# A change to a kernel

A Trainium2 kernel in raw Bass. Each change is traced through the code before it is run; then its result is given, and at the end why.

## The inputs

From the reference program:

~~~python
kernel_name = 'mk_flamingo_gated_d4_seqx_r8_67a261'
~~~

The reference program's inputs, by name, type and shape:

~~~text
x: float32 [8, 128, 128]
ctx_1024: float32 [8, 128, 128]
fside_BxSxS2_0: float32 [8, 128, 128]
mask_BxSxS2_ik1: int32 [8, 128, 128]
g_xattn: float32 [4]
g_ffn: float32 [4]
L0_xattn_igate_w: float32 [8, 384]
L0_xattn_igate_b: float32 [8]
L0_xattn_fgate_w: float32 [8, 384]
L0_xattn_fgate_b: float32 [8]
L0_xattn_ln_scale: float32 [128]
L0_ffn_Wr: float32 [8, 128]
L0_ffn_br: float32 [8]
L0_ffn_W1: float32 [8, 512, 128]
L0_ffn_b1: float32 [8, 512]
L0_ffn_W2: float32 [8, 128, 512]
L0_ffn_b2: float32 [8, 128]
L1_xattn_wq_w: float32 [128, 128]
L1_xattn_wq_b: float32 [128]
L1_xattn_wk_w: float32 [128, 128]
L1_xattn_wk_b: float32 [128]
L1_xattn_wv_w: float32 [128, 128]
L1_xattn_wv_b: float32 [128]
L1_xattn_dense_w: float32 [128, 128]
L1_xattn_dense_b: float32 [128]
L1_ffn_packed_weight: int32 [4096]
L1_ffn_weight_scale: float32 [1]
L1_ffn_bias: float32 [128]
L2_xattn_wq_k: float32 [128, 128]
L2_xattn_wq_b: float32 [128]
L2_xattn_wk_k: float32 [128, 128]
L2_xattn_wk_b: float32 [128]
L2_xattn_wv_k: float32 [128, 128]
L2_xattn_wv_b: float32 [128]
L2_xattn_wo_k: float32 [128, 128]
L2_xattn_wo_b: float32 [128]
L2_ffn_gate_w: float32 [64, 128]
L2_ffn_w_gate: float32 [64, 96, 128]
L2_ffn_w_up: float32 [64, 96, 128]
L2_ffn_w_down: float32 [64, 128, 96]
L3_xattn_wq: float32 [128, 128]
L3_xattn_wk: float32 [128, 128]
L3_xattn_wv: float32 [128, 128]
L3_xattn_wo: float32 [128, 128]
L3_xattn_rel_bias: float32 [32, 16]
L3_ffn_router_w: float32 [128, 8]
L3_ffn_gate_w: float32 [8, 128, 128]
L3_ffn_up_w: float32 [8, 128, 128]
L3_ffn_down_w: float32 [8, 128, 128]
L3_ffn_shared_gate_w: float32 [128, 256]
L3_ffn_shared_up_w: float32 [128, 256]
L3_ffn_shared_down_w: float32 [256, 128]
~~~

## The kernel

This version passes the check below. Parts that the changes do not touch are left out, as marked.

~~~python
from contextlib import ExitStack
import numpy as np
import concourse.bass as bass
from concourse import mybir
NB, S, D = 8, 128, 128
TOK = NB * S
HALF = TOK // 2
F0, E0 = 512, 8
F2, E2, K2 = 96, 64, 8
F3, E3 = 128, 8
H0, DH0 = 8, 16
NH, DH = 16, 8
CH0 = E0 * F0 // 128
CH2 = E2 * F2 // 128
CH3R = E3 * F3 // 128
CH3 = CH3R + 2
# ... lines 17 to 27 left out
def gated_mix_program(nc, t, out):
    fp32, fp16, bf16 = mybir.dt.float32, mybir.dt.float16, mybir.dt.bfloat16
# ... lines 30 to 32 left out
    with ctx:
# ... lines 34 to 36 left out
        def sem(name):
            if name not in sems:
                sems[name] = ctx.enter_context(nc.semaphore(name))
            return sems[name]
# ... lines 41 to 46 left out
        X = sb("X", [128, NB, D])
        XN = sb("XN", [128, NB, D])
        XH, XL = sb("XH", [128, NB, S], fp16), sb("XL", [128, NB, S], fp16)
        CF = sb("CF", [128, NB, S])
        CHI, CLO = sb("CHI", [128, NB, S], fp16), sb("CLO", [128, NB, S], fp16)
        WF = sb("WF", [128, W_ALL])
        WH, WL = sb("WH", [128, W_ALL], fp16), sb("WL", [128, W_ALL], fp16)
        BF = sb("BF", [4, D])
        BH, BL = sb("BH", [4, D], fp16), sb("BL", [4, D], fp16)
        BR = sb("BR", [128, E0])
        EYE, EYEH = sb("EYE", [128, 128]), sb("EYEH", [128, 128], fp16)
        JMC = sb("JMC", [128, 2])
        FLIP = sb("FLIP", [128, 128], fp16)
        G = sb("G", [128, 8])
        GF = sb("GF", [128, 8])
        LNS = sb("LNS", [128, D])
        LSG = sb("LSG", [128, D])
        FB1 = sb("FB1", [128, D])
        FB1G = sb("FB1G", [128, D])
# ... lines 66 to 70 left out
        B2F, B2H, B2L = sb("B2F", [E0, D]), sb("B2H", [E0, D], fp16), sb("B2L", [E0, D], fp16)
        GPT = sb("GPT", [128, NB, S])
        NMA, NMB = sb("NMA", [128, NB, S], fp16), sb("NMB", [128, NB, S], fp16)
        DGH, DGL = sb("DGH", [128, 128], fp16), sb("DGL", [128, 128], fp16)
        IOTA = sb("IOTA", [128, 8])
        CW = sb("CW", [128, NB, 128], fp16)
        CT = sb("CT", [128, TOK], fp16)
        WRH, WRL = sb("WRH", [128, 8, 128], fp16), sb("WRL", [128, 8, 128], fp16)
# ... lines 79 to 82 left out
        MB = sb("MB", [128, 2, 4, 128], fp16)
        MF = sb("MF", [128, 3, NH])
        QX = sb("QX", [128, 2, 4, S], fp16)
        REC = sb("REC", [128, 128])
        AT = sb("AT", [128, 2, S])
        ATH, ATL = sb("ATH", [128, 2, S], fp16), sb("ATL", [128, 2, S], fp16)
# ... lines 89 to 91 left out
        UF, DF = sb("UF", [128, 2, 256]), sb("DF", [128, 2, 128])
        UH, UL = sb("UH", [128, 2, 256], fp16), sb("UL", [128, 2, 256], fp16)
        DNH, DNL = sb("DNH", [128, 2, 128], fp16), sb("DNL", [128, 2, 128], fp16)
        SEL = sb("SEL", [128, 2, 128], fp16)
        SELE = sb("SELE", [128, E0, 128], fp16)
        PS = ctx.enter_context(nc.psum_tensor("PS", [128, 8 * 512], fp32))
        def bank(i, n=1):
            return PS[:, 512 * i:512 * (i + n)]
# ... lines 100 to 104 left out
        TLO = piece(6144, 2048, fp16).rearrange("p (e n) -> p e n", e=4)
        KU, QU = (piece(at, 4 * TOK, fp16).rearrange("p (g b s) -> p g b s", g=4, b=NB) for at in (8192, 10240))
        TBF = (piece(2048, 2048), piece(4096, 2048))
        TBH, TBL = (piece(at, 4096, fp16).rearrange("p (i n) -> p i n", i=2) for at in (12288, 14336))
        WG = piece(13440, 384).rearrange("p (c n) -> p c n", c=3)
        WGH, WGL = (piece(at, 256, fp16).rearrange("p (c g v n) -> p c g v n", c=2, g=2, v=2) for at in (13824, 13952))
        IG, FG, EG, LF, CS, AG, MG, NG = (piece(4352 + 128 * i, 128) for i in range(8))
        AGT, ENT = piece(5376, 128), piece(5504, 128)
        MGH, MT = piece(5632, 128, fp16), piece(5696, 128, fp16)
        MGL = piece(5760, 128, fp16)
# ... lines 115 to 118 left out
        SELC = sb("SELC", [128, NB * H0], fp16)
# ... lines 120 to 123 left out
        QSH, QSL = (piece(at, 2 * TOK, fp16).rearrange("p (j b s) -> p j b s", j=2, b=NB) for at in (5952, 6976))
# ... lines 125 to 132 left out
        LG, LE, LM, LK = (piece(at, NB * E2).rearrange("p (b e) -> p b e", b=NB) for at in (6144, 6656, 7168, 7680))
        M8 = sb("M8", [128, NB, 8])
        I8 = sb("I8", [128, NB, 8], u32)
        I8F = sb("I8F", [128, NB, 2])
        ZS = sb("ZS", [128, 4, NB])
        SG, TG, HF = (piece(at, 1024).rearrange("p (i n) -> p i n", i=2) for at in (1024, 2048, 3072))
        HHI, HLO = (piece(at, 2048, fp16).rearrange("p (u i n) -> p u i n", u=2, i=2) for at in (4096, 5120))
# ... lines 140 to 142 left out
        WB = [piece(at, 1024) for at in (8192, 9216)]
        SG1 = (SG, TG)
# ... lines 145 to 147 left out
        WT = sb("WT", [128, 128], fp16)
        WSC = sb("WSC", [128, 1])
        AMX = sb("AMX", [128, 4, NB])
        XS = piece(7168, NB * D).rearrange("p (b d) -> p b d", b=NB)
        XQ = piece(16384, NB * D, fp16).rearrange("p (b d) -> p b d", b=NB)
        XQT = sb("XQT", [128, NB, D], fp16)
# ... lines 154 to 157 left out
        def settled(eng, name):
            eng.sem_inc(sem("settled_" + name), 1)
# ... lines 160 to 187 left out
        def pool_zeros(pool, b):
            if b < 4:
                pool.memset(V32[:, 2 * b:2 * b + 2], 0.0).then_inc(sem("consts32"), 1)
            else:
                pool.memset((MB, CW, WRH, WRL)[b - 4][:], 0.0).then_inc(sem(("consts32", "consts", "consts_wr", "consts_wr")[b - 4]), 1)
        def context_act(act):
            act.wait_ge(sem("ld_ctxt"), 16)
            for i in range(2):
                h = slice(4 * i, 4 * i + 4)
                act.activation(CHI[:, h, :], CF[:, h, :], ACT.Copy).then_inc(sem("c_high"), 1)
        def values_act(act):
            act.wait_ge(sem("ld_ctok"), 16)
            act.wait_ge(sem("ones_vp"), 1)
            act.activation(VP.rearrange("p b h d -> p (b h) d")[:, :, 0:DH0],
                           CTOK.rearrange("p (n d) -> p n d", d=DH0), ACT.Copy).then_inc(sem("v_in"), 1)
# ... lines 203 to 227 left out
        def late_dve(dve, k):
# ... lines 229 to 238 left out
            if k == 1:
                dve.tensor_copy(WH[:, 812:W_ALL], WF[:, 812:W_ALL]).then_inc(sem("w_high"), 1)
                dve.wait_ge(sem("w_high"), 2)
                for wq in WQ:
                    dve.tensor_scalar(WH[:, wq], WF[:, wq], DH ** -0.5, None, ALU.mult).then_inc(sem("w_high"), 1)
            if k == 2:
                dve.wait_ge(sem("ld_late"), 16 * len(LATE))
                dve.wait_ge(sem("ld_late"), 16 * len(LATE))
                for a in range(2):
                    dve.tensor_scalar(BQK[:, a, 0, :], BQK[:, a, 0, :], DH ** -0.5, None, ALU.mult).then_inc(sem("scaled"), 1)
                dve.wait_ge(sem("scaled"), 2)
                for i in range(2):
                    dve.tensor_scalar(LOB[:, :, i, :], BQK[:, :, i, :], LOM[:, i:i + 1], None, ALU.mult).then_inc(sem("lob"), 1)
            if k == 3:
                dve.tensor_scalar(DGH[:], EYE[:], MASK_HI, None, ALU.mult).then_inc(sem("eyes"), 1)
                dve.tensor_scalar(DGL[:], EYE[:], MASK_LO, None, ALU.mult).then_inc(sem("eyes"), 1)
                dve.wait_ge(sem("ld_late"), 16 * len(LATE))
                dve.tensor_scalar(FB1G[:], FB1[:], G[:, 5:6], None, ALU.mult).then_inc(sem("fb1_gained"), 1)
            if k in (4, 5):
                dve.wait_ge(sem("ld_late"), 16 * len(LATE))
                dve.tensor_scalar((NMA, NMB)[k - 4][:].rearrange("p b s -> p (b s)"), MI[:, k - 4, :], -MASK_UNIT, MASK_UNIT,
                                  ALU.mult, ALU.add).then_inc(sem("eyes"), 1)
# ... lines 261 to 264 left out
            if k == 6:
                unpack_dve(dve)
                dve.wait_ge(sem("w_low"), 4)
                for wq in WQ:
                    dve.scalar_tensor_tensor(WL[:, wq], WF[:, wq], DH ** -0.5, WH[:, wq], ALU.mult, ALU.subtract)\
# ... lines 270 to 276 left out
        def ln_mean(dve, k, b, s):
            dve.wait_ge(sem("ln_stat"), NB * k + b + 1)
            if not (isinstance(b, int) and s == b):
# ... lines 280 to 286 left out
        def ln_apply(eng, k, b, s, to, src=X):
            eng.wait_ge(sem("ln_rstd"), NB * k + b + 1)
            eng.tensor_scalar(XN[:, to, :], src[:, b, :], MV[:, s, 0:1], RSTD[:, s:s + 1],
                              ALU.subtract, ALU.mult).then_inc(sem("ln_xn"), 1)
        def norm_dve(dve, k, between=None):
# ... lines 292 to 297 left out
            for b in range(NB):
                ln_apply(dve, k, b, b, b)
# ... lines 300 to 308 left out
        def half_apply_dve(dve, k, i):
            for b in range(4 * i, 4 * i + 4):
                ln_apply(dve, k, b, b, b)
# ... lines 312 to 327 left out
        def turn_act(act, j, halves=(0, 1), at=(0, 1)):
            for i in halves:
                act.wait_ge(sem("xt_turned"), NB * j + 4 * (i + 1))
                act.activation(XH[:, 4 * i:4 * i + 4, :].rearrange("p b s -> p (b s)"), bank(at[i]), ACT.Copy)\
# ... lines 332 to 343 left out
        def turn_one_act(act, j, b):
            act.wait_ge(sem("xt_turned"), NB * j + b + 1)
            act.activation(XH[:, b, :], bank(7)[:, 128:256], ACT.Copy).then_inc(sem("xt_high"), 1)
# ... lines 347 to 387 left out
        def gates_dve(dve):
# ... lines 389 to 400 left out
            dve.tensor_tensor_scan(CS, ONE[:], LF, 0.0, ALU.mult, ALU.add).then_inc(sem("g_rows"), 1)
# ... lines 402 to 409 left out
            dve.scalar_tensor_tensor(MT, MGH, NEGB[:, 0:1], MG, ALU.mult, ALU.add).then_inc(sem("g_max"), 1)
# ... lines 411 to 415 left out
        def queries_dve(dve):
            dve.wait_ge(sem("ld_jmc"), 16)
            dve.wait_ge(sem("xt_low"), NB)
            for dst, src in ((QSH, XH), (QSL, XL)):
                for j in range(2):
                    dve.tensor_scalar(dst[:, j], src[:], JMC[:, j:j + 1], None, ALU.mult).then_inc(sem("q_heads"), 1)
# ... lines 422 to 428 left out
        def columns_act(act):
            act.wait_ge(sem("ag_turned"), 1)
            act.activation(AGT, bank(7)[:, 0:128], ACT.Copy).then_inc(sem("ag_columns"), 1)
# ... lines 432 to 475 left out
        def weigh_dve(dve, n):
# ... lines 477 to 481 left out
            dve.tensor_tensor(CM[n % 3].rearrange("p (i s) -> p i s", i=2),
                              bank(2 + 2 * w, 2).rearrange("p (i s) -> p i s", i=2)[:, :, 0:256],
                              DM[n % 4].rearrange("p (i s) -> p i s", i=2), ALU.mult).then_inc(sem("m_c"), 1)
# ... lines 485 to 496 left out
        def out_act(act, b):
# ... lines 498 to 500 left out
            act.activation(OT[:, b % 2].rearrange("p w s -> p (w s)"), bank(6)[:, 0:256], ACT.Copy).then_inc(sem("m_out"), 1)
# ... lines 502 to 510 left out
        def heads_dve(dve, b):
# ... lines 512 to 527 left out
            dve.tensor_tensor(HH[:, u, :].rearrange("p (h d) -> p h d", h=H0), sums[:, :, 0:DH0], along(NRM[:, u, :], DH0),
                              ALU.mult).then_inc(sem("m_heads"), 1)
# ... lines 530 to 540 left out
            dve.scalar_tensor_tensor(HA[:, u, :], HH[:, u, :], HMV[:, u, 0:1], LSG[:], ALU.subtract, ALU.mult)\
                .then_inc(sem("h_scaled"), 1)
        def heads_pool(pool, b):
# ... lines 544 to 550 left out
            pool.tensor_tensor(HA[:, u, :], HA[:, u, :], HRS[:, u:u + 1].to_broadcast([128, D]), ALU.mult)\
# ... lines 552 to 558 left out
        def next_pool(pool, b):
            ln_rstd(pool, 1, b, b)
            pool.wait_ge(sem("ln_rstd"), NB + b + 1)
            pool.tensor_scalar(NMR[:, b:b + 1], MV[:, b, 0:1], -1.0, RSTD[:, b:b + 1], ALU.mult, ALU.mult)\
# ... lines 563 to 613 left out
        def mlstm_dve(dve):
            dve.wait_ge(sem("gains_done"), 1)
            dve.wait_ge(sem("ld_lns"), 16)
            dve.tensor_scalar(LSG[:], LNS[:], G[:, 0:1], None, ALU.mult).then_inc(sem("ln_scale"), 1)
# ... lines 618 to 629 left out
        def mlstm_pool(pool):
            pool.wait_ge(sem("n_exp"), 1)
            pool.tensor_scalar(ENT, ENT, 1e-6, None, ALU.add).then_inc(sem("n_eps"), 1)
            for b in range(NB):
                pool_zeros(pool, b)
                heads_pool(pool, b)
                if b >= 2:
                    next_pool(pool, b - 2)
# ... lines 638 to 644 stand in the diff
            logits = bank(2)[:, 0:NB * E].rearrange("p (b e) -> p b e", b=NB)
# ... lines 646 to 652 stand in the diff
                last = products(pe, logits[:, b, :], pairs)
# ... lines 654 to 660 stand in the diff
        def route_act(act, m):
            E = ROUTES[m][0]
# ... lines 663 to 672 stand in the diff
            steps = [0]
            def step(ins, wait=True):
                steps[0] += 1
# ... lines 676 to 682 stand in the diff
            if m == 0:
                dve.wait_ge(sem("ld_br"), 16)
                step(dve.tensor_tensor(lg, logits, over(BR[:], NB), ALU.add))
            else:
                step(dve.tensor_copy(lg, logits))
            for b in range(NB):
                step(dve.max(M8[:, b, :], LG[:, b, 0:E]), b == NB - 1)
            if m == 1:
                step(dve.tensor_tensor(le, lg, along(M8[:, :, 0], E), ALU.subtract))
                assert steps[0] == R_EXP[m]
                for b in range(NB):
                    step(dve.match_replace(LM[:, b, 0:E], M8[:, b, :], LG[:, b, 0:E], -3e38), b == NB - 1)
                step(dve.tensor_tensor(lk, lm, lg, ALU.not_equal))
                dve.wait_ge(sem("r_exp"), m)
                step(dve.tensor_reduce(ZS[:, 0, :], le, AX, ALU.add))
                step(dve.tensor_tensor(le, le, lk, ALU.mult))
                step(dve.tensor_reduce(ZS[:, 1, :], le, AX, ALU.add))
                step(dve.scalar_tensor_tensor(ZS[:, 2, :], ZS[:, 0, :], 1e-20, ZS[:, 1, :], ALU.mult, ALU.add))
# ... lines 701 to 711 stand in the diff
                    .then_inc(sem("r_weights"), 1)
                return
            step(dve.tensor_tensor(lk, over(IOTA[:], NB), along(I8F[:, :, 0], E), ALU.is_equal))
            step(dve.tensor_tensor(lg, over(IOTA[:], NB), along(I8F[:, :, 1], E), ALU.is_equal))
            step(dve.tensor_tensor(lk, lk, lg, ALU.add))
            dve.wait_ge(sem("r_exp"), m)
            step(dve.tensor_reduce(ZS[:, 0, :], le, AX, ALU.add))
# ... lines 719 to 725 stand in the diff
               dict(n=CH3, at=CH0 + CH2, gat=0, gated=True))
        def moe_sp(sp, m, c, u, first=False):
            M = MOE[m]
            a = M["at"] + c
            n = 256 if M["gated"] else 128
            if not first:
                sp.wait_ge(sem("e_up_ready"), 2 * a - 2)
            settled(sp, "sp")
            sp.dma_start(UF[:, u, 0:n], t[f"up{m}"][c]).then_inc(sem(f"e_up_in{u}"), 16)
            if not first:
                sp.wait_ge(sem("e_down_ready"), 2 * a - 2)
            settled(sp, "sp")
# ... lines 738 to 745 stand in the diff
            M = MOE[m]
            a, n = M["at"] + c, 256 if M["gated"] else 128
            if not first:
                if m == 0 or (isinstance(c, int) and c < 2):
                    pool.wait_ge(sem("e_gate"), 2 * a - 2)
                else:
                    pool.wait_ge(sem(f"e_up{m}"), 2 * c - 2)
                if m == 2 and isinstance(c, int) and c < 2:
                    pool.wait_ge(sem("e_up1"), 2 * CH2)
            pool.wait_ge(sem(f"e_up_in{u}"), 16 * (M["at"] // 2 + 1) + 16 * h)
# ... lines 756 to 760 left out
        def moe_pool_down(pool, m, c, u, h, first=False):
            M = MOE[m]
            a = M["at"] + c
            if not first:
                pool.wait_ge(sem("e_down"), 2 * a - 2)
            pool.wait_ge(sem(f"e_down_in{u}"), 16 * (M["at"] // 2 + 1) + 16 * h)
            settled(pool, "pool")
            pool.tensor_copy(DNH[:, u, :], DF[:, u, :]).then_inc(sem("e_down_ready"), 1)
            pool.wait_ge(sem("e_down_ready"), 2 * a + 1)
            pool.tensor_tensor(DNL[:, u, :], DF[:, u, :], DNH[:, u, :], ALU.subtract)\
                .then_inc(sem("e_down_ready"), 1)
        def moe_pe_up(pe, m, c, u, h, hf, first=False):
            M = MOE[m]
# ... lines 774 to 781 stand in the diff
            if M["gated"]:
                if m == 2 and not (isinstance(ga, int) and ga == 0):
                    pe.wait_ge(sem("e_gated"), 2 * ga + hf - 1)
                products(pe, bank(2 + hf), three(UH[:, u, 128:256], UL[:, u, 128:256], XHh[hf], XLh[hf]))\
# ... lines 786 to 793 stand in the diff
                pe.wait_ge(sem("e_own"), 2 * ex + hf - 1)
            if not first:
                settled(pe, "pe")
            pe.matmul(bank(4 + hf), SELE[:, ex, :] if first else SELE[:, bass.ds(ex, 1), :].rearrange("p o n -> p (o n)"),
                      CT[:, HALF * hf:HALF * hf + HALF], start=True, stop=True).then_inc(sem("e_owner"), 1)
        def moe_pe_down(pe, m, c, u, hf, start=False, stop=False, at=6, kept=None):
# ... lines 800 to 806 left out
        def moe_act_silu(act, m, c, u, hf, first=False):
            M = MOE[m]
            a = M["at"] + c
            act.wait_ge(sem("e_gate"), 2 * a + hf + 1)
            if M["gated"]:
                if not (isinstance(c, int) and c == 0):
                    act.wait_ge(sem("e_gated"), 2 * c + hf - 1)
                act.activation(SG[:, hf, :], bank(hf), ACT.Silu).then_inc(sem("e_act"), 1)
# ... lines 815 to 819 left out
        def moe1_act_silu(act, c, u):
            a = CH0 + c
            if not (isinstance(c, int) and c < 2):
# ... lines 823 to 827 left out
        def moe1_act(act):
            def step(c, u):
                if not (isinstance(c, int) and c == CH2 - 1):
                    moe1_act_silu(act, c + 1, 1 - u)
                if isinstance(c, int) and c == 0:
                    moe1_rows_act(act)
                for hf in range(2):
                    moe_act_high(act, 1, c, u, hf)
# ... lines 836 to 838 left out
            with act.Fori(1, CH2 // 2 - 1) as i:
                step(2 * i, 0)
                step(2 * i + 1, 1)
            step(CH2 - 2, 0)
            step(CH2 - 1, 1)
        def moe_act_high(act, m, c, u, hf, early=False):
            M = MOE[m]
            a = M["at"] + c
# ... lines 847 to 853 stand in the diff
                act.wait_ge(sem("e_down"), 2 * a - 4 + hf + 1)
            act.activation(HHI[:, u, hf, :], (bank(4 + hf), HF[:, hf, :])[m // 2] if m else RH[u][:, hf, :], ACT.Copy).then_inc(sem("e_high"), 1)
        def moe_dve_hidden(dve, m, c, u, hf):
            M = MOE[m]
            a, ga = M["at"] + c, M["gat"] + c
# ... lines 859 to 867 stand in the diff
            dve.wait_ge(sem("e_up1"), 2 * c + 2)
            dve.wait_ge(sem("e_low"), 2 * (CH0 + c))
            dst = HF.rearrange("p i n -> p (i n)") if isinstance(c, int) and c < 2 else bank(4, 2)
            dve.tensor_tensor(dst, SG1[u].rearrange("p i n -> p (i n)"), bank(2, 2), ALU.mult).then_inc(sem("w1_gated"), 1)
        def moe1_dve_weigh(dve, c, u, h):
            dve.wait_ge(sem("w1_gated"), c + 1)
            if isinstance(c, int) and c < 2:
                for hf in range(2):
                    dve.wait_ge(sem("w1_spread"), 2 * c + hf + 1)
                    dve.tensor_tensor(bank(4 + hf), HF[:, hf, :], bank(4 + hf), ALU.mult)\
# ... lines 878 to 880 left out
            for hf in range(2):
                dve.tensor_tensor(bank(4 + hf), bank(4 + hf), WB[u][:, HALF * hf:HALF * hf + HALF], ALU.mult)\
                    .then_inc(sem("w1_second" if hf else "w1_first"), 1)
        SPANS = (((0, 96, 0), (96, 128, 1)), ((0, 64, 1), (64, 128, 2)), ((0, 32, 2), (32, 128, 3)))
        def moe1_sp_up(sp, c, u, fresh=False):
# ... lines 886 to 889 left out
        def moe1_sp_down(sp, c, u, fresh=False):
# ... lines 891 to 894 left out
        def moe1_sp_weights(sp, c, ex, k):
            if not (isinstance(c, int) and c < 4):
                sp.wait_ge(sem("w1_first"), c - 1)
                sp.wait_ge(sem("w1_second"), c - 1)
            for lo, hi, j in SPANS[k % 3]:
                settled(sp, "sp")
                sp.dma_start(WB[k % 2][lo:hi, :], t["w1"][bass.ds(ex + j, 1), :].to_broadcast([hi - lo, TOK]))                    .then_inc(sem(f"w1_in{k % 2}"), 16)
        def moe1_sp(sp):
# ... lines 903 to 911 left out
            def step(c, ex, k, up=True, down=True):
                moe1_sp_weights(sp, c, ex, k)
                if up:
                    moe1_sp_up(sp, c + 2, k % 2)
                if down:
                    moe1_sp_down(sp, c, k % 2)
            for k in range(2, 6):
                step(k, 4 * (k // 3), k)
            with sp.Fori(1, CH2 // 6 - 1) as i:
# ... lines 921 to 925 left out
        def moe1_pool(pool):
# ... lines 927 to 929 left out
            def step(c, u, h, up=True, down=True):
                if up:
                    moe_pool_up(pool, 1, c + 2, u, h + 1)
                if down:
                    moe_pool_down(pool, 1, c + 1, 1 - u, h + u)
            step(0, 0, 0)
            step(1, 1, 0)
            with pool.Fori(1, CH2 // 2 - 1) as i:
# ... lines 938 to 956 left out
        def moe1_pe_up(pe, c, u):
            if not (isinstance(c, int) and c == 0):
# ... lines 959 to 961 left out
        def moe1_pe(pe):
            pe.wait_ge(sem("xt_low"), NB * MOE_TURN[1])
            def step(c, u, h):
                static = isinstance(c, int)
                moe1_pe_up(pe, c, u)
                if not (static and c == CH2 - 1):
                    moe1_pe_gate(pe, c + 1, 1 - u, h + u)
                if static and c == 0:
                    moe1_rows_pe(pe)
                if static and c < 2:
                    moe1_pe_select(pe, c)
                if not (static and c == 0):
                    for hf in range(2):
                        moe_pe_down(pe, 1, c - 1, 1 - u, hf, start=static and c == 1)
# ... lines 976 to 978 left out
            with pe.Fori(1, CH2 // 2 - 1) as i:
# ... lines 980 to 992 left out
        def moe1_rows_act(act):
            for i in range(2):
                act.wait_ge(sem("w1_turned"), i + 1)
                act.activation(WROWS[:, HALF * i:HALF * i + HALF], bank(4 + i)[0:E2, :], ACT.Copy).then_inc(sem("w1_rows"), 1)
        def moe_dve_low(dve, m, c, u, hf):
            a = MOE[m]["at"] + c
            dve.wait_ge(sem("e_high"), 2 * a + hf + 1)
            src = (RH[u][:, hf, :], bank(4 + hf), HF[:, hf, :])[m]
            dve.tensor_tensor(HLO[:, u, hf, :], src, HHI[:, u, hf, :], ALU.subtract).then_inc(sem("e_low"), 1)
        def moe_dve_own(dve, ex, hf, first=False):
            dve.wait_ge(sem("e_owner"), 2 * ex + hf + 1)
            if not (isinstance(ex, int) and ex == 0):
                dve.wait_ge(sem("e_kept"), 2 * ex + hf - 1)
            dve.tensor_copy(OWN[:, hf, :], bank(4 + hf)).then_inc(sem("e_own"), 1)
        def moe_dve_keep(dve, ex, hf, at):
            dve.wait_ge(sem("e_own"), 2 * ex + hf + 1)
            dve.wait_ge(sem("e_down"), 8 * ex + 7 + hf)
            settled(dve, "dve")
            dve.copy_predicated(YS[:, HALF * hf:HALF * hf + HALF], OWN[:, hf, :].bitcast(i32), bank(at + hf))\
# ... lines 1012 to 1022 stand in the diff
            with eng.Fori(1, E0 // 2) as i:
                for k in range(8):
                    step(8 * i + k, k % 2, 4 * i + k // 2, 2 * i + k // 4, k)
        OUT = (6, 2)
        def moe0_pe(pe):
            pe.wait_ge(sem("ld_late"), 16 * len(LATE))
            def step(c, u, h, ex, k):
                first = isinstance(c, int)
                if first and k == 2:
                    route_turn_pe(pe, 0)
                    pe.wait_ge(sem("r_ct"), 1)
                if k % 4 == 2:
                    for hf in range(2):
                        moe_pe_own(pe, ex, hf, first=first)
                for hf in range(2):
                    moe_pe_up(pe, 0, c, u, h, hf, first=first and c == 0)
                if not (first and c == 0):
                    for hf in range(2):
                        moe_pe_down(pe, 0, c - 1, 1 - u, hf, start=k % 4 == 1, stop=k % 4 == 0, at=OUT[(k + 7) // 4 % 2],
                                    kept=None if first or k % 4 != 1 else 2 * ex - 3)
# ... lines 1043 to 1047 left out
            for hf in range(2):
                products(pe, bank(4 + hf), [(b2, CT[0:E0, HALF * hf:HALF * hf + HALF]) for b2 in (B2H[:], B2L[:])])\
                    .then_inc(sem("e_bias"), 1)
        def moe0_act(act):
            act.wait_ge(sem("ld_late"), 16 * len(LATE))
            def step(c, u, h, ex, k):
                static = isinstance(c, int)
                if static and k == 2:
                    route_act(act, 0)
                for hf in range(2):
                    moe_act_silu(act, 0, c, u, hf, first=static and c < 2)
                    moe_act_high(act, 0, c, u, hf, early=static and c < 2)
            experts(act, step)
        def moe0_dve(dve):
            def step(c, u, h, ex, k):
                for hf in range(2):
                    moe_dve_low(dve, 0, c, u, hf)
                if isinstance(c, int):
                    late_dve(dve, k)
                if k % 4 in (1, 2) and not (isinstance(c, int) and k < 4):
                    moe_dve_keep(dve, ex - 1, k % 4 - 1, OUT[1 - k // 4])
                if k % 4 == 3:
                    for hf in range(2):
                        moe_dve_own(dve, ex, hf, first=isinstance(c, int))
# ... lines 1072 to 1079 left out
        def moe_loads(sp, m):
# ... lines 1081 to 1083 left out
            chunks(sp, m, lambda c, u, h: moe_sp(sp, m, c, u, first=m == 0 and isinstance(c, int)))
        def moe_pool(pool, m):
# ... lines 1086 to 1088 left out
            def step(c, u, h):
                fresh = m == 0 and isinstance(c, int)
                moe_pool_up(pool, m, c, u, h, first=fresh)
                moe_pool_down(pool, m, c, u, h, first=fresh)
            chunks(pool, m, step)
        def moe_pe(pe, m):
            n = MOE[m]["n"]
# ... lines 1096 to 1107 stand in the diff
            if m == 0:
                moe0_pe(pe)
                pe.wait_ge(sem("e_kept"), 2 * E0 - 2)
            else:
                chunks(pe, m, step)
                for hf in range(2):
                    moe_pe_down(pe, m, n - 1, 1, hf, stop=True)
# ... lines 1115 to 1125 left out
                    last = pe.transpose(bank(i)[:, 128 * (b % 4):128 * (b % 4) + 128], YS[:, 128 * b:128 * b + 128], EYE[:])
                last.then_inc(sem("y_turned"), 1)
        def moe_act(act, m):
            n = MOE[m]["n"]
            if m == 0:
                moe0_act(act)
                return
# ... lines 1133 to 1138 stand in the diff
                moe1_act(act)
            else:
                chunks(act, m, step)
            for i in range(2):
                act.wait_ge(sem("e_down"), 2 * (MOE[m]["at"] + n) - 1 + i)
                act.activation(YS[:, HALF * i:HALF * i + HALF], bank(6 + i), ACT.Copy).then_inc(sem("y_out"), 1)
        def moe_dve(dve, m):
            n = MOE[m]["n"]
            def step(c, u, h):
                if m == 1:
                    moe1_dve_gate(dve, c, u)
                    moe1_dve_weigh(dve, c, u, h)
                else:
                    for hf in range(2):
                        moe_dve_hidden(dve, m, c, u, hf)
                for hf in range(2):
                    moe_dve_low(dve, m, c, u, hf)
# ... lines 1156 to 1159 left out
        def moe_x_dve(dve, m, i):
# ... lines 1161 to 1163 left out
            dve.scalar_tensor_tensor(xs, bank(i), G[:, g:g + 1], xs, ALU.mult, ALU.add).then_inc(sem("x_moe"), 1)
# ... lines 1165 to 1180 left out
        def threefold(eng, a):
            if a:
                eng.wait_ge(sem("p_done"), PROJ * a)
            for dst, src in ((WRH, WH), (WRL, WL)):
                src = src[:, W_ATT[a]:W_ATT[a] + 256].rearrange("p (x d) -> p x d", d=DH)
                eng.tensor_copy(dst[:].rearrange("p w (j c d) -> p (w j) c d", j=4, c=4)[:, :, 0:3, :],
# ... lines 1187 to 1218 left out
        def proj_act(act, a, kind, e):
# ... lines 1220 to 1222 left out
            if c == "v":
# ... lines 1224 to 1227 left out
                act.activation(dst, bk.rearrange("p (x j d) -> p x j d", j=4, d=DH), ACT.Copy).then_inc(sem("p_v"), 1)
# ... lines 1229 to 1353 left out
        def att_max_split(dve, a, b, u):
# ... lines 1355 to 1360 left out
            dve.tensor_scalar(mb[:, :, :, 24], mf[0], 1.0 / MAX_UNITS[0], None, ALU.mult).then_inc(sem("a_msplit"), 1)
            dve.wait_ge(sem("a_msplit"), s(1))
            dve.scalar_tensor_tensor(mf[1], mb[:, :, :, 24], -MAX_UNITS[0], mf[0], ALU.mult, ALU.add).then_inc(sem("a_msplit"), 1)
            dve.wait_ge(sem("a_msplit"), s(2))
            dve.tensor_scalar(mb[:, :, :, 25], mf[1], 1.0 / MAX_UNITS[1], None, ALU.mult).then_inc(sem("a_msplit"), 1)
            dve.wait_ge(sem("a_msplit"), s(3))
            dve.scalar_tensor_tensor(mf[2], mb[:, :, :, 25], -MAX_UNITS[1], mf[1], ALU.mult, ALU.add).then_inc(sem("a_msplit"), 1)
            dve.wait_ge(sem("a_msplit"), s(4))
            dve.tensor_copy(mb[:, :, :, 26], mf[2]).then_inc(sem("a_msplit"), 1)
        def att_max_pe(pe, a, b, u):
# ... lines 1371 to 1379 left out
            for g in range(4):
                last = pe.transpose(bank(6).bitcast(fp16)[:, 128 * g:128 * g + 128], MB[:, u, g, :], EYEH[:])
            last.then_inc(sem("a_mt"), 1)
        def att_max_dve(dve, a, b, u):
# ... lines 1384 to 1387 left out
            dve.tensor_tensor(QX[:, u], bank(6).bitcast(fp16)[:, 0:512].rearrange("p (g s) -> p g s", g=4), QU[:, :, b, :], ALU.add)\
# ... lines 1389 to 1415 left out
        def att_group(pool, b, j):
            pool.wait_ge(sem("a_exp"), 4 * (NB + b) + j + 1)
            pool.tensor_tensor(PG[:, j, :].rearrange("p (g s) -> p g s", g=4),
                               PF[:, j, :].rearrange("p (g s) -> p g s", g=4), over(GPT[:, b, :], 4), ALU.mult)\
# ... lines 1420 to 1439 left out
        def att_norm(dve, a, b, u):
# ... lines 1441 to 1446 left out
            dve.tensor_tensor(AT[:, u, :], bank(4 + u)[:, 0:128], REC[:], ALU.mult).then_inc(sem("a_norm"), 1)
        def att_high(act, a, b, u):
# ... lines 1449 to 1452 left out
            act.activation(ATH[:, u, :], AT[:, u, :], ACT.Copy).then_inc(sem("a_at_hi"), 1)
        def att_low(eng, a, b, u):
            n = NB * a + b
            eng.wait_ge(sem("a_at_hi"), n + 1)
            if n >= 2:
                eng.wait_ge(sem("a_out"), n - 1)
            eng.tensor_tensor(ATL[:, u, :], AT[:, u, :], ATH[:, u, :], ALU.subtract).then_inc(sem("a_at_lo"), 1)
# ... lines 1460 to 1471 left out
        def att_x(dve, a, b, u):
            n = NB * a + b
            dve.wait_ge(sem("a_out"), n + 1)
            dve.scalar_tensor_tensor(X[:, b, :], bank(7)[:, 0:128], G[:, a + 1:a + 2], X[:, b, :], ALU.mult, ALU.add)\
# ... lines 1476 to 1543 left out
        def att_dve(dve, a):
            k, j = NEXT[a]
            own = a == 1
# ... lines 1547 to 1560 left out
            for b in range(NB):
# ... lines 1562 to 1565 left out
                if own and b >= 2:
# ... lines 1567 to 1581 left out
                if own and b >= 3:
                    ln_apply(dve, k, b - 3, b - 3, b - 3)
# ... lines 1584 to 1587 left out
            if own:
# ... lines 1589 to 1592 left out
            if a == 0:
                quant_x_dve(dve, 0)
            if own:
                ln_apply(dve, k, NB - 3, NB - 3, NB - 3)
            residual(NB - 2)
            if j:
                turn_one_dve(dve, j, NB - 3)
# ... lines 1600 to 1605 stand in the diff
                half_stats_dve(dve, NORM[1], 0)
# ... lines 1607 to 1613 stand in the diff
        def att_pool(pool, a):
            k = NEXT[a][0]
            for b in range(NB):
                u = b % 2
                if a == 1:
                    for j in range(4):
                        att_group(pool, b, j)
# ... lines 1621 to 1623 left out
                if b >= 2:
                    ln_rstd(pool, k, b - 2, b - 2)
                    ln_apply(pool, k, b - 2, b - 2, b - 2)
# ... lines 1627 to 1629 left out
                    att_low(pool, a, b - 1, 1 - u)
                if a == 0 and b == 0:
                    threefold(pool, 1)
                if a == 0 and 1 <= b < 7:
                    t5_pool(pool, 2 * b - 2)
                    t5_pool(pool, 2 * b - 1)
            if a != 1:
# ... lines 1637 to 1644 stand in the diff
            pe.matmul(bank(3)[0:NH, :], RB[:], OH[:].rearrange("k i n -> k (i n)"), start=True, stop=True)\
                .then_inc(sem("t5_values"), 1)
        def t5_act(act):
            act.wait_ge(sem("t5_values"), 1)
            act.activation(TV[:].rearrange("h i n -> h (i n)"), bank(3)[0:NH, :], ACT.Copy).then_inc(sem("t5_values"), 1)
        def t5_sp(sp):
            sp.wait_ge(sem("t5_values"), 2)
# ... lines 1652 to 1676 left out
        def quant_max_dve(dve, i):
# ... lines 1678 to 1685 left out
            dve.tensor_scalar(AMX[:, 3, h], AMX[:, 2, h], 127.0, None, ALU.mult).then_inc(sem("q_step"), 1)
        def quant_scale_dve(dve, i):
            h, at = HF4[i], 8 * i
            dve.wait_ge(sem("q_step"), at + 4)
            dve.tensor_tensor(XS[:, h, :], XN[:, h, :], along(AMX[:, 3, h], D), ALU.mult).then_inc(sem("q_step"), 1)
# ... lines 1691 to 1694 left out
        def quant_round_dve(dve, i):
# ... lines 1696 to 1700 left out
            dve.tensor_scalar(AMX[:, 1, h], AMX[:, 0, h], WSC[:, 0:1], G[:, 5:6], ALU.mult, ALU.mult)\
# ... lines 1702 to 1705 left out
        def quant_turn_pe(pe, i):
            pe.wait_ge(sem("q_rounded"), i + 1)
            for b in range(4):
                last = pe.transpose(bank(Q_TURN[i]).bitcast(fp16)[:, 128 * b:128 * b + 128], XQ[:, 4 * i + b, :], EYEH[:])
            last.then_inc(sem("q_turned"), 1)
        def quant_act(act, i):
            act.wait_ge(sem("q_turned"), i + 1)
            act.activation(XQT[:, HF4[i], :].rearrange("p b s -> p (b s)"), bank(Q_TURN[i]).bitcast(fp16)[:, 0:512], ACT.Copy)\
# ... lines 1714 to 1726 left out
        def quant_x_dve(dve, i):
            dve.wait_ge(sem("q_product"), i + 1)
            for b in range(4 * i, 4 * i + 4):
                dve.wait_ge(sem("x_biased"), b + 1)
                dve.scalar_tensor_tensor(X[:, b, :], bank(Q_PROD[i])[:, 128 * (b % 4):128 * (b % 4) + 128], AMX[:, 1, b:b + 1],
                                         X[:, b, :], ALU.mult, ALU.add).then_inc(sem("x_quant"), 1)
# ... lines 1733 to 1810 left out
        def _(pe):
# ... lines 1812 to 1818 left out
            head_pe(pe, 0)
            att_pe(pe, 0)
            head_pe(pe, 1)
            att_pe(pe, 1)
            route_pe(pe, 1)
            moe_pe(pe, 1)
# ... lines 1825 to 1831 stand in the diff
    exact = half // 2
    far = np.maximum(np.abs(distance), 1).astype(np.float32)
    large = exact + (np.log(far / np.float32(exact)) / np.float32(np.log(128 / exact)) * np.float32(half - exact)).astype(np.int32)
    return (distance > 0) * half + np.where(np.abs(distance) < exact, np.abs(distance), np.minimum(large, half - 1))
def _layout(i):
    f32, f16 = np.float32, np.float16
    a = {k: np.asarray(v) for k, v in i.items()}
# ... lines 1839 to 1841 left out
    r["ctok"] = a["ctx_1024"].transpose(1, 0, 2).reshape(S, NB * D)
    r["gpt"] = a["fside_BxSxS2_0"].transpose(2, 0, 1)
    m = a["mask_BxSxS2_ik1"]
    r["masks"] = np.stack([m.transpose(1, 0, 2).reshape(S, -1), m.transpose(2, 0, 1).reshape(S, -1)], axis=1)
    r["gains"] = np.broadcast_to(np.concatenate([a["g_xattn"], a["g_ffn"]]), (128, 8))
    r["lns"] = np.broadcast_to(a["L0_xattn_ln_scale"], (128, D))
    r["fb1"] = np.broadcast_to(a["L1_ffn_bias"], (128, D))
    wgate = np.zeros((D, 3, 2, 2, 4, 8), f32)
    for c in range(3):
        for g, name in enumerate("if"):
            w = a[f"L0_xattn_{name}gate_w"][:, D * c:D * c + D].T
            for v in range(2):
                wgate[:, c, g, v, v] = wgate[:, c, g, v, 2 + v] = w
    r["wgate"] = wgate.reshape(D, 3, 128)
# ... lines 1856 to 1860 left out
    r["wsmall"] = np.concatenate(packed, axis=1)
    r["brow"] = np.stack([a[f"L{l}_xattn_{w}_b"] for l, ws in ((1, ("wv", "dense")), (2, ("wv", "wo"))) for w in ws])
    r["br"] = np.broadcast_to(a["L0_ffn_br"], (128, E0))
    bqk = np.zeros((4, 4, DH, 3, 2, 4), f32)
    for l in range(2):
        for c, w in enumerate(("wq", "wk")):
            bqk[:, 0:3, :, l, c] = a[f"L{l + 1}_xattn_{w}_b"].reshape(4, 4, DH).transpose(1, 2, 0)[:, None]
    bqk[:, 3, 0, 0::2, 1] = 1
    bqk[:, 3, 0:3, 1, 1] = np.array(MAX_UNITS)[:, None]
    r["bqk"] = bqk.reshape(128, 3, 2, 4)
    r["gb"] = np.stack([np.tile(a[f"L0_xattn_{g}gate_b"], 16) for g in "if"], axis=1)
    r["b1"] = a["L0_ffn_b1"].reshape(CH0, 128).T
    r["b2"] = a["L0_ffn_b2"]
    r["rel"] = a["L3_xattn_rel_bias"]
    r["packed"] = a["L1_ffn_packed_weight"].reshape(32, 128).T
    r["wscale"] = np.broadcast_to(a["L1_ffn_weight_scale"], (128, 1))
    r["up0"] = a["L0_ffn_W1"].reshape(CH0, 128, D).transpose(0, 2, 1)
    r["down0"] = a["L0_ffn_W2"].transpose(0, 2, 1).reshape(CH0, 128, D)
# ... lines 1879 to 1887 stand in the diff
    r["flip"] = np.eye(128, dtype=f16)[::-1]
    r["lom"] = (p[:, None] % 32 // DH == np.array([2, 1])).astype(f32)
    r["one8"] = np.broadcast_to(np.arange(32) // DH == np.arange(4)[:, None], (128, 4, 32)).astype(f32)
    r["jmc"] = ((p[:, None] % 32) // DH0 == np.arange(2)).astype(f32) * f32(DH0 ** -0.5)
    r["caus"] = np.where(p[:, None] <= p, 0.0, 1e30).astype(f32)
    r["negb"] = -(p[:, None] % 32 >= 16).astype(f32)
    sel = np.zeros((4, 2, 2, H0, NB, H0), f16)
    for b in range(NB):
        for h in range(H0):
            sel[b % 4, :, b // 4, h, b, h] = 1
    r["selc"] = sel.reshape(128, NB * H0)
    i255 = np.arange(255) - 127
    oh = np.zeros((NBUCKET, 2, 256), f32)
    oh[_buckets(i255), 0, np.arange(255)] = 1
    oh[_buckets(-i255), 1, np.arange(255)] = 1
# ... lines 1903 to 1912 stand in the diff
    import concourse.bacc as bacc
    from concourse.bass_utils import run_bass_kernel_spmd
    nc = bacc.Bacc("TRN2", target_bir_lowering=False, num_devices=1)
    arrays, t = {}, {}
    for name, array in _layout(inputs).items():
        arrays["in_" + name] = array
# ... lines 1919 to 1921 left out
    out = nc.dram_tensor("out_0_dram", (128, NB, D), mybir.dt.float32, kind="ExternalOutput").ap()
    gated_mix_program(nc, t, out)
    got = run_bass_kernel_spmd(nc, [arrays], core_ids=[0]).results[0]["out_0_dram"]
    return np.ascontiguousarray(got.transpose(1, 0, 2))
~~~

## The check

Each version is built for the chip and then run in the instruction-level simulator with its race detector on. The run must end, and the outputs must be finite and agree with the reference within bounds. A version can fail by a data race, a semaphore race, a deadlock, NaN or inf, wrong values, a read of memory that it has not written, or a refusal by the build. The simulator fills memory that was never written with NaN and refuses most reads of bytes that still belong to an earlier tile.

## Change 1, to the kernel above

~~~diff
--- before.py
+++ after.py
@@ -638,7 +638,7 @@
             next_pool(pool, NB - 2)
             next_pool(pool, NB - 1)
         ROUTES = ((E0, W_R0), (E2, W_R2), (E3, W_R3))
-        R_EXP = (None, 1 + NB + 1, 1 + 2 * NB + 1)
+        R_EXP = (None, 1 + NB + 1, 1 + NB + 1)
         def route_pe(pe, m):
             E, w = ROUTES[m]
             ws = slice(w, w + E)
@@ -646,7 +646,7 @@
             if m == 0:
                 pe.wait_ge(sem("wr_split"), 2)
             pe.wait_ge(sem("xt_low"), NB * MOE_TURN[m])
-            if m == 1:
+            if m:
                 logits = bank(6)[:, 0:NB * E].rearrange("p (b e) -> p b e", b=NB)
             for b in range(NB):
                 pairs = [(XH[:, b, :], WH[:, ws]), (XL[:, b, :], WH[:, ws]), (XH[:, b, :], WL[:, ws])]
@@ -654,7 +654,7 @@
             last.then_inc(sem("r_logits"), 1)
         def route_turn_pe(pe, m):
             pe.wait_ge(sem("r_weights"), m // 2 + 1)
-            turned = bank(3).bitcast(fp16)
+            turned = bank((3, None, 4)[m]).bitcast(fp16)
             for b in range(NB):
                 last = pe.transpose(turned[:, 128 * b:128 * b + 128], CW[:, b, :], EYEH[:])
             last.then_inc(sem("r_turned"), 1)
@@ -663,10 +663,11 @@
             if m > 0:
                 act.wait_ge(sem(f"r{m}_step"), R_EXP[m])
                 act.activation(LE[:, :, 0:E], (LE if m == 1 else LM)[:, :, 0:E], ACT.Exp).then_inc(sem("r_exp"), 1)
-            if m == 1:
-                return
+            if m == 0:
+                route_turn_act(act, m)
+        def route_turn_act(act, m):
             act.wait_ge(sem("r_turned"), m // 2 + 1)
-            act.activation(CT[:], bank(3).bitcast(fp16), ACT.Copy).then_inc(sem("r_ct"), 1)
+            act.activation(CT[:], bank((3, None, 4)[m]).bitcast(fp16), ACT.Copy).then_inc(sem("r_ct"), 1)
         def route_dve(dve, m):
             E = ROUTES[m][0]
             logits = bank(2)[:, 0:NB * E].rearrange("p (b e) -> p b e", b=NB)
@@ -676,7 +677,7 @@
                 ins.then_inc(sem(f"r{m}_step"), 1)
                 if wait:
                     dve.wait_ge(sem(f"r{m}_step"), steps[0])
-            if m == 1:
+            if m:
                 logits = bank(6)[:, 0:NB * E].rearrange("p (b e) -> p b e", b=NB)
             dve.wait_ge(sem("r_logits"), m + 1)
             lg, lm, le, lk = LG[:, :, 0:E], LM[:, :, 0:E], LE[:, :, 0:E], LK[:, :, 0:E]
@@ -701,11 +702,11 @@
                 step(dve.reciprocal(ZS[:, 3, :], ZS[:, 2, :]))
                 dve.tensor_tensor(le, le, along(ZS[:, 3, :], E), ALU.mult).then_inc(sem("w1_weights"), 1)
                 return
-            for b in range(NB):
-                step(dve.max_index(I8[:, b, :], M8[:, b, :], LG[:, b, 0:E]), b == NB - 1)
             if m == 2:
                 step(dve.tensor_tensor(lm, lg, along(M8[:, :, 0], E), ALU.subtract))
                 assert steps[0] == R_EXP[m]
+            for b in range(NB):
+                step(dve.max_index(I8[:, b, :], M8[:, b, :], LG[:, b, 0:E]), b == NB - 1)
             step(dve.tensor_copy(I8F[:], I8[:, :, 0:2]))
             if m == 0:
                 dve.tensor_tensor(CW[:, :, 0:E], over(IOTA[:], NB), along(I8F[:, :, 0], E), ALU.is_equal)\
@@ -719,7 +720,6 @@
             step(dve.reciprocal(ZS[:, 1, :], ZS[:, 0, :]))
             step(dve.tensor_tensor(le, le, along(ZS[:, 1, :], E), ALU.mult))
             step(dve.tensor_tensor(le, le, lk, ALU.mult))
-            step(dve.memset(CW[:, :, E:E + 1], 1.0))
             step(dve.tensor_copy(CW[:, :, 0:E], le))
             dve.tensor_tensor(CW[:, :, 16:16 + E], le, CW[:, :, 0:E], ALU.subtract).then_inc(sem("r_weights"), 1)
         MOE = (dict(n=CH0, at=0, gat=0, gated=False), dict(n=CH2, at=CH0, gat=0, gated=True),
@@ -738,8 +738,10 @@
             sp.dma_start(DF[:, u, :], t[f"down{m}"][c]).then_inc(sem(f"e_down_in{u}"), 16)
             if m == 0:
                 return
-            if not (isinstance(c, int) and c < 2):
-                sp.wait_ge(sem("e_weight"), 2 * c - 2)
+            if isinstance(c, int) and c < 2:
+                return
+            if not (isinstance(c, int) and c < 4):
+                sp.wait_ge(sem("e_weight"), 2 * c - 6)
             settled(sp, "sp")
             sp.dma_start(SEL[:, u, :], t[f"sel{m}"][c]).then_inc(sem(f"e_sel_in{u}"), 16)
         def moe_pool_up(pool, m, c, u, h, first=False):
@@ -774,8 +776,6 @@
             a, ga = M["at"] + c, M["gat"] + c
             if hf == 0:
                 pe.wait_ge(sem("e_up_ready"), 2 * a + 2)
-                if m == 2:
-                    pe.wait_ge(sem(f"e_sel_in{u}"), 16 * (M["gat"] // 2 + 1) + 16 * h)
             if not first:
                 pe.wait_ge(sem("e_act"), 2 * a + hf - 1)
             products(pe, bank(hf), three(UH[:, u, 0:128], UL[:, u, 0:128], XHh[hf], XLh[hf])).then_inc(sem("e_gate"), 1)
@@ -786,8 +786,12 @@
                     .then_inc(sem("e_up2"), 1)
             if m < 2:
                 return
-            if not (isinstance(ga, int) and ga == 0):
-                pe.wait_ge(sem("e_hidden"), 2 * ga + hf - 1)
+            if isinstance(c, int) and c < 2:
+                return
+            if hf == 0:
+                pe.wait_ge(sem(f"e_sel_in{u}"), 16 * h)
+            if not (isinstance(c, int) and c == 2):
+                pe.wait_ge(sem("e_hidden"), 2 * c + hf - 5)
             products(pe, bank(4 + hf), [(SEL[:, u, :], CT[:, HALF * hf:HALF * hf + HALF])]).then_inc(sem("e_weight"), 1)
         def moe_pe_own(pe, ex, hf, first=False):
             if not (isinstance(ex, int) and ex == 0):
@@ -847,7 +851,10 @@
             if m == 1:
                 act.wait_ge(sem("w1_second" if hf else "w1_first"), c + 1)
             elif m == 2:
-                act.wait_ge(sem("e_hidden"), 2 * c + hf + 1)
+                if isinstance(c, int) and c < 2:
+                    act.wait_ge(sem("e_gated"), 2 * c + hf + 1)
+                else:
+                    act.wait_ge(sem("e_hidden"), 2 * c + hf - 3)
             else:
                 act.wait_ge(sem("e_act"), 2 * a + hf + 1)
             if not early:
@@ -859,9 +866,12 @@
             dve.wait_ge(sem("e_act"), 2 * a + hf + 1)
             dve.wait_ge(sem("e_low"), 2 * a + hf - 1)
             dve.wait_ge(sem("e_up2"), 2 * ga + hf + 1)
-            dve.tensor_tensor(TG[:, hf, :], SG[:, hf, :], bank(2 + hf), ALU.mult).then_inc(sem("e_gated"), 1)
+            alone = isinstance(c, int) and c < 2
+            dve.tensor_tensor((HF if alone else TG)[:, hf, :], SG[:, hf, :], bank(2 + hf), ALU.mult).then_inc(sem("e_gated"), 1)
+            if alone:
+                return
             dve.wait_ge(sem("e_gated"), 2 * ga + hf + 1)
-            dve.wait_ge(sem("e_weight"), 2 * ga + hf + 1)
+            dve.wait_ge(sem("e_weight"), 2 * c + hf - 3)
             dve.tensor_tensor(HF[:, hf, :], TG[:, hf, :], bank(4 + hf), ALU.mult).then_inc(sem("e_hidden"), 1)
         def moe1_dve_gate(dve, c, u):
             dve.wait_ge(sem("e_act"), 2 * (CH0 + c) + 2)
@@ -1012,11 +1022,12 @@
                 .then_inc(sem("e_kept"), 1)
         def chunks(eng, m, step):
             n = MOE[m]["n"]
-            step(0, 0, 0)
-            step(1, 1, 0)
-            with eng.Fori(0, n // 2 - 1) as i:
-                step(2 * i + 2, 0, i + 1)
-                step(2 * i + 3, 1, i + 1)
+            head = 2 if m == 2 else 1
+            for c in range(2 * head):
+                step(c, c % 2, c // 2)
+            with eng.Fori(head, n // 2) as i:
+                step(2 * i, 0, i)
+                step(2 * i + 1, 1, i)
         def experts(eng, step):
             for k in range(8):
                 step(k, k % 2, k // 2, k // 4, k)
@@ -1096,12 +1107,14 @@
             if m == 1:
                 moe1_pe(pe)
                 return
-            if m:
-                pe.wait_ge(sem("r_ct"), 2)
             pe.wait_ge(sem("xt_low"), NB * MOE_TURN[m])
             def step(c, u, h):
+                if isinstance(c, int) and c == 2:
+                    pe.wait_ge(sem("r_ct"), 2)
                 for hf in range(2):
                     moe_pe_up(pe, m, c, u, h, hf)
+                if isinstance(c, int) and c == 0:
+                    route_turn_pe(pe, 2)
                 if not (isinstance(c, int) and c == 0):
                     for hf in range(2):
                         moe_pe_down(pe, m, c - 1, 1 - u, hf, start=isinstance(c, int) and c == 1)
@@ -1133,6 +1146,8 @@
             def step(c, u, h):
                 for hf in range(2):
                     moe_act_silu(act, m, c, u, hf)
+                if isinstance(c, int) and c == 0:
+                    route_turn_act(act, 2)
                 for hf in range(2):
                     moe_act_high(act, m, c, u, hf)
             if m == 1:
@@ -1600,6 +1615,8 @@
             if own:
                 att_low(dve, a, NB - 1, 1)
                 ln_apply(dve, k, NB - 2, NB - 2, NB - 2)
+            if a == 2:
+                ln_apply(dve, k, NB - 2, NB - 2, NB - 2)
             residual(NB - 1)
             if a == 0:
                 ln_apply(dve, k, NB - 2, NB - 2, NB - 2)
@@ -1607,7 +1624,7 @@
                 ln_apply(dve, k, NB - 1, NB - 1, NB - 1)
             if j:
                 turn_one_dve(dve, j, NB - 2)
-            if own:
+            if a:
                 ln_apply(dve, k, NB - 1, NB - 1, NB - 1)
             if j:
                 turn_one_dve(dve, j, NB - 1)
@@ -1637,8 +1654,6 @@
                 att_low(pool, a, NB - 1, 1)
             for b in (NB - 2, NB - 1):
                 ln_rstd(pool, k, b, b)
-                if a == 2:
-                    ln_apply(pool, k, b, b, b)
         def t5_pe(pe):
             pe.wait_ge(sem("ld_late"), 16 * len(LATE))
             pe.wait_ge(sem("ld_late"), 16 * len(LATE))
@@ -1825,7 +1840,6 @@
             head_pe(pe, 2)
             att_pe(pe, 2)
             route_pe(pe, 2)
-            route_turn_pe(pe, 2)
             moe_pe(pe, 2)
 def _buckets(distance):
     half = NBUCKET // 2
@@ -1879,9 +1893,9 @@
     r["up1"] = np.concatenate([a[f"L2_ffn_{w}"].reshape(CH2, 128, D).transpose(0, 2, 1) for w in ("w_gate", "w_up")], axis=2)
     r["down1"] = a["L2_ffn_w_down"].transpose(0, 2, 1).reshape(CH2, 128, D)
     shared = [a[f"L3_ffn_shared_{w}_w"].reshape(D, 2, 128).transpose(1, 0, 2) for w in ("gate", "up")]
-    r["up2"] = np.concatenate([np.concatenate([a["L3_ffn_gate_w"], shared[0]]),
-                               np.concatenate([a["L3_ffn_up_w"], shared[1]])], axis=2)
-    r["down2"] = np.concatenate([a["L3_ffn_down_w"], a["L3_ffn_shared_down_w"].reshape(2, 128, D)])
+    r["up2"] = np.concatenate([np.concatenate([shared[0], a["L3_ffn_gate_w"]]),
+                               np.concatenate([shared[1], a["L3_ffn_up_w"]])], axis=2)
+    r["down2"] = np.concatenate([a["L3_ffn_shared_down_w"].reshape(2, 128, D), a["L3_ffn_down_w"]])
     p = np.arange(128)
     r["eye"] = np.eye(128, dtype=f32)
     r["sel1f"] = (np.arange(256).reshape(1, 2, 128) // F2 == np.arange(E2)[:, None, None]).astype(f32)
@@ -1903,10 +1917,8 @@
     r["onehot"] = oh
     r["sele"] = np.repeat(np.eye(128, E0, dtype=f16)[:, :, None], 128, axis=2)
     sel = np.zeros((CH3, 128, 128), f16)
-    for c in range(CH3):
-        sel[c, min(c, E3)] = 1
-        if c < E3:
-            sel[c, 16 + c] = 1
+    for ex in range(E3):
+        sel[2 + ex, ex] = sel[2 + ex, 16 + ex] = 1
     r["sel2"] = sel
     return {k: np.ascontiguousarray(v) for k, v in r.items()}
 def kernel(**inputs):
~~~

### Trace

1. Hunks in order.
- `R_EXP[2]` goes from 18 to 10. Route logits for m=2 move from bank 2 to bank 6, and the m=2 transposes and CT copy move from bank 3 to bank 4.
- `route_turn_act` is split out of `route_act`. `max_index` moves after the `lm` subtraction. The memset of CW column E is dropped.
- `moe_sp` skips SEL for c<2, and its wait becomes 2c-6.
- `moe_pe_up` drops the early SEL wait and skips weighting for c<2. `e_sel_in`, `e_hidden` and `e_weight` are renumbered in PE, Act and DVE. HF is written directly for c<2.
- `chunks` gets `head`. PE waits `r_ct` at c==2 and turns CW at c==0, and Act copies CT at c==0.
- In att a==2, `ln_apply` for blocks 6 and 7 moves from Pool to DVE.
- `up2`, `down2` and `sel2` put the shared chunks first.

2. Constants. F3=128 and E3=8 give CH3R=8 and CH3=10. CH0=32 and CH2=48, so M["at"]=80 for m=2 and `gat`=0.

3. Does `R_EXP[2]`=10 match the step count? `tensor_copy` is step 1, eight `max` reach 9, and the subtract is 10, so `assert steps[0] == R_EXP[m]` holds. Act waits r2_step 10, reads LM and writes LE. `max_index` afterwards reads M8 and LG, neither touched by Act. LG is overwritten only later, by the `is_equal` steps, each waited on by `step`. `le` is reduced after `r_exp` 2. Sound.

4. Trip arithmetic of `chunks`. With head=2, c=0..3 are static with (u,h)=(0,0),(1,0),(0,1),(1,1). `Fori(2, 5)` then gives c=4..9 with h=2..4. For m=0, head=1 yields c=0,1 and then i from 1 with h=i, the same trips as before. Pool waits `e_up_in{u}` 16*(40+1)+16*h: forty earlier loads per slot (16+24), so c=9 asks for 16*45, its own load. For static c=2 Pool takes `e_up2` >= 2, both up products of chunk 0, the last users of UH slot 0.

5. SEL. The first load on slot 0 is c=2 and the wait is 16*h=16; c=4 waits 32; c=9 on slot 1 is the fourth load and waits 64. Reuse: at c=4 SP waits `e_weight` 2, the two products of c=2; at c=9 it waits 12, which is both products of c=7, since 2*(7-2)+2=12. PE has itself waited for the earlier load before those products, so the loads of one slot do not overlap.

6. `e_weight` and `e_hidden`. Chunk c, half hf is number 2(c-2)+hf+1 = 2c+hf-3. DVE waits exactly that for the weight, and Act waits it for hidden. PE at c=3 waits `e_hidden` 1+hf, releasing bank 4+hf from chunk 2; at c=9 it waits 13+hf, chunk 8's. c==2 skips that wait; what guards it is handled in step 8.

7. `e_gated` still counts every chunk, so 2c+hf+1 for c<2 is right in Act, and PE's 2*ga+hf-1 still releases bank 2+hf. Can the direct HF write at c=1 clobber chunk 0? DVE first waits `e_low` 2a+hf-1, chunk 0's low; that low waited `e_high`, so both readers of HF are finished. At c=0 the same wait points to chunk 47 of m=1. For c=2, TG's prior users are in m=1.

8. Banks under the new overlap. PE now issues up products (banks 0 to 3) while DVE is routing. Logits sit in bank 6, so DVE's read of them does not meet those writes. The first write of bank 6 by down is at step 1, on PE after `route_turn_pe`, which waited `r_weights` 2; DVE gives that long after its logits copy. The transposes fill bank 4: 8*128 fp16 is 2 KiB, one bank. Act reads it, and PE's first weight product into bank 4 is at c==2 after `pe.wait_ge(sem("r_ct"), 2)`. The counts fit: m=0 gives 1, m=2 the second. m=0 still reaches the copy through `if m == 0: route_turn_act(act, m)`.

9. Is there a cycle around the delayed turn?
- PE: up of c=0 needs only `e_up_ready`, `xt_low` and old `e_act`, then it waits `r_weights`.
- DVE: the route needs `r_logits` and `r_exp`; Act issues that Exp before any Silu.
- Act: Silu c=0 waits `e_gate`, then `r_turned`, then high waits `e_gated`, which DVE gives after the route without needing Act's high of c=0.
- PE up c=1 waits `e_act` and `e_gated` of chunk 0; both arrive.
- Down of c=0 follows. No cycle.

10. Scratch overlap during routing. The route uses 6144 to 8192 in LG, LE, LM and LK. SG, TG and HF span 1024 to 4096, HHI 4096 to 5120, HLO 5120 to 6144. These are disjoint. Attention scratch in 1024 to 6144 has lines left out; all these writes follow `xt_low`, which depends on the last attention residual, so its consumers precede.

11. Values. Chunks 0 and 1 of `up2`/`down2` are the shared halves, (2,128,·) in both concatenations, and they get no weight, matching the old constant 1. `sel[2+ex, ex]` and `[.., 16+ex]` add the high and low parts of expert ex. Column 8 of CW is no longer set; row 8 of every SEL is zero, and Pool's memset initialised CW, so CT stays finite.

12. LN move. Can DVE's wait for rstd(6) before `residual(NB - 1)` deadlock? Pool reaches `ln_rstd` of 6 after its `att_low` of block 7, which needs Act's high of block 7, hence DVE's `att_norm` of 7. The loop body's lines are partly left out, but the a==1 path issues `att_low(dve, a, NB - 1, 1)` at this same point, so its `att_norm` precedes in the function. `ln_rstd` of 6 needs stats from `residual(NB - 2)`, already issued. Residual 7 needs `a_at_lo`, which Pool gives first. Block 7's apply comes after residual 7 and after the turn of 6, which needs `ln_xn` only through block 6.

13. Can `ln_xn` be met by the wrong increment, with Pool giving blocks 0 to 5 and DVE 6 and 7? DVE's apply of 6 waits `ln_rstd` of 6, issued on Pool after its apply of 5. The Trainium skill on GPSIMD describes a strict FIFO per core and completion only when all eight cores have finished, so the apply of 5 completes first. `tensor_scalar` with two per-partition scalars is the form DVE already uses in `half_apply_dve`. Each block is applied once, since Pool's two calls are removed.

14. Weighing. Every renumbered wait agrees with its increments, and no ordering gap or cycle was found. The riskiest new access is the reuse of bank 4, CT turn then weight product, closed by the `r_ct` wait at c==2; next is bank 6, closed by `r_weights`. The remaining doubt is in attention lines left out around the LN move. The forecast is a pass.

Verdict before the run: it passes the check (chance of passing: 87 in 100).

### Result

The version passed the check. It also gave the right result on a Trainium2 chip.

## Why change 1 passed

A near version failed with a data race:

~~~text
RaceCondition: Single-core race (core 0)
WRITE(UF) without proper synchronization with prior op WRITE(UF) that updates e_up_in0 to 16, but this WRITE only waited on e_up_in0 >= 0. Both are SDMA packets (numbered per (queue, engine) ring, over the whole run, in the order their producers registered them): prior is packets on HWDGE queue of SP (qSPDynamicHW) engines 0,1,2,3,4,5,6,7,8,9,10,11,12,13,14,15 (#27 on engine 0); current is packets on HWDGE queue of SP (qSPDynamicHW) engines 0,1,2,3,4,5,6,7,8,9,10,11,12,13,14,15 (#31 on engine 0): same ring (engine 0), but no packet from #27 up to (not including) #31 carries DMB or WB, and a bi [cut]
[cut]
~~~

From that version to this one:

~~~diff
--- before.py
+++ after.py
@@ -1023,9 +1023,10 @@
         def chunks(eng, m, step):
             n = MOE[m]["n"]
-            for c in range(4):
+            head = 2 if m == 2 else 1
+            for c in range(2 * head):
                 step(c, c % 2, c // 2)
-            with eng.Fori(1, n // 2 - 1) as i:
-                step(2 * i + 2, 0, i + 1)
-                step(2 * i + 3, 1, i + 1)
+            with eng.Fori(head, n // 2) as i:
+                step(2 * i, 0, i)
+                step(2 * i + 1, 1, i)
         def experts(eng, step):
             for k in range(8):
~~~

The change needs m=2's chunks 2 and 3 unrolled, because its new branches test `isinstance(c, int) and c == 2` and, in `moe_sp`, `isinstance(c, int) and c < 4`. The helper `chunks` is shared, and for m=0 a Python-int `c` also means "nothing to wait for": `chunks(sp, m, lambda c, u, h: moe_sp(sp, m, c, u, first=m == 0 and isinstance(c, int)))`, and `fresh` in `moe_pool` likewise.

The near version had `for c in range(4)` for every m. At m=0, c=2, u=0, `moe_sp` then skipped `sp.wait_ge(sem("e_up_ready"), 2 * a - 2)` and started a second load into UF slot 0. That fits the message: a WRITE(UF) after the one that "updates e_up_in0 to 16", having waited only on `e_up_in0 >= 0`. The message names buffer and semaphore; that the chunks are 0 and 2 is likely.

`head = 2 if m == 2 else 1` leaves only c=0 and 1 static for m=0. From c=2 the loop value makes `first` false, so SP waits `e_up_ready` 2, given by Pool after chunk 0 landed and was split. The rule comes from code and message; the DMA page agrees that one queue does not order two DMAs' writes.

The trace in hindsight. The right outcome rests on step 4: "For m=0, head=1 yields c=0,1 and then i from 1 with h=i, the same trips as before". Recounted, that is c=0,1, then i=1 to 15 giving c=2 to 31. The step did not say why it matters, namely that `first` and `fresh` hang on `isinstance(c, int)`. Steps 9, 10 and 12 lean partly on left-out lines: the call order in Act and DVE, attention scratch, and the attention loop. The passes in the simulator and on the chip settle those doubts for the runs made.

To carry over. When a shared loop helper changes how many trips are unrolled, check every caller that uses `isinstance(c, int)` to skip a wait, and confirm that each buffer slot is still filled at most once without one.
